# A change to a kernel

A Trainium2 kernel in raw Bass. Each change is traced through the code before it is run; then its result is given, and at the end why.

## The inputs

The reference program's inputs, by name, type and shape:

~~~text
L0_attn_hidden_states: float32 [1, 1024, 256]
L0_attn_Wq: float32 [256, 2048]
L0_attn_Wk: float32 [256, 2048]
L0_attn_Wv: float32 [256, 2048]
L0_attn_Wo: float32 [2048, 256]
L0_ffn_router_weight: float32 [16, 256]
L0_ffn_router_bias: float32 [16]
L0_ffn_gate_up_proj: float32 [16, 256, 512]
L0_ffn_gate_up_proj_bias: float32 [16, 512]
L0_ffn_down_proj: float32 [16, 256, 256]
L0_ffn_down_proj_bias: float32 [16, 256]
L1_attn_Wk: float32 [256, 256]
L1_attn_Wv: float32 [256, 256]
L1_attn_Wr: float32 [256, 256]
L1_attn_time_decay: float32 [256]
L1_ffn_gate_w: float32 [16, 256]
L1_ffn_w_gate: float32 [16, 256, 176]
L1_ffn_w_up: float32 [16, 256, 176]
L1_ffn_w_down: float32 [16, 176, 256]
L1_ffn_sw_gate: float32 [256, 352]
L1_ffn_sw_up: float32 [256, 352]
L1_ffn_sw_down: float32 [352, 256]
~~~

## The kernel

This version passes the check below. Parts that the changes do not touch are left out, as marked.

~~~python
from contextlib import ExitStack
import concourse.bass as bass
from concourse import mybir
F32 = mybir.dt.float32
F32R = mybir.dt.float32r
BF16 = mybir.dt.bfloat16
U32 = mybir.dt.uint32
ALU = mybir.AluOpType
ACT = mybir.ActivationFunctionType
AX_X = mybir.AxisListType.X
P = 128
T, H = 1024, 256
NT, KC = T // P, H // P
# ... lines 14 to 16 left out
HALF = WINDOW // 2
SCALE = HD ** -0.5
WIN = P + WINDOW
# ... lines 20 to 23 left out
EXPERTS, FD, TOPK = 16, 256, 4
# ... lines 25 to 27 left out
UNITS = (["sg0", "gate00", "up00", "gate10", "up10", "q1", "k1", "down00", "down10",
# ... lines 29 to 41 left out
ID = 176
IC = ID // 2
SD = 352
S_CHUNKS = [(0, 128), (128, 256), (256, 352)]
CAP = 128
GW = H + EXPERTS
NONE = 999.0
RING = ([(u, "dve") for u in ("wkT", "wvT", "wrT", "gwT", "xT00", "xT01", "xT10", "xT11", "logits")] +
# ... lines 50 to 55 left out
def after(i, per, n):
    return i * per + (per + n)
# ... lines 58 to 63 left out
def ring_reads(u, reader):
    return sum(r == reader for _, r in RING[:RNAMES.index(u) + 1])
def build(nc, x, wq, wk, wv, wo, rw, rb, gup, gub, dnp, dnb, l1, out):
    with ExitStack() as ctx:
        def sb(name, shape, dt=F32, c=ctx):
            return c.enter_context(nc.sbuf_tensor(name, shape, dt))
        def sem(name):
            return ctx.enter_context(nc.semaphore(name))
        ident = sb("ident", [P, P])
# ... lines 73 to 85 left out
        small = sb("small", [P, 8])
# ... lines 87 to 130 left out
        decay = sb("decay", [P, KC])
        xr = [sb(f"xr{n}", [P, NT, GW], F32R) for n in "hl"]
# ... lines 133 to 135 left out
        sgu_raw = sb("sgu_raw", [P, 2, KC, SD])
        sgu = [sb(f"sgu{n}", [P, 2, KC, SD], F32R) for n in "hl"]
# ... lines 138 to 143 left out
        xn2 = sb("xn2", [P, NT, H])
        ek = xn2[:].rearrange("p (c t) h -> p c (t h)", c=KC)
        av = sb("av", [P, KC, T])
        rT = sb("rT", [P, KC, T])
        den = sb("den", [P, KC, T])
# ... lines 149 to 151 left out
        tt2, gs2, mid = (room[:, n * ID:(n + 1) * ID] for n in range(3))
        xg = room[:, 3 * ID:3 * ID + GW]
# ... lines 154 to 156 left out
        before = sb("before", [P, P], BF16)
# ... lines 158 to 165 left out
        wsc = sb("wsc", [P, 1])
        xgT = [sb(f"xgT{n}", [P, KC, CAP], F32R) for n in "hl"]
        midT = [sb(f"midT{n}", [IC, 2, CAP], F32R) for n in "hl"]
        eo = [sb(f"eo{n}", [P, H], F32R) for n in "hl"]
        pm = [ctx.enter_context(nc.psum_tensor("stage", [P, 2, T], F32)),
              ctx.enter_context(nc.psum_tensor("ps_s", [P, 512], F32)),
              ctx.enter_context(nc.psum_tensor("ps_t", [P, 512], F32)),
              ctx.enter_context(nc.psum_tensor("ps_o", [P, T], F32))]
        stage, ps_s, ps_t, ps_o = pm
        y = stage[:].rearrange("p a (b h) -> p (a b) h", h=H)
        ring = [ps_s[:], ps_t[:], ps_o[:, 0:512], ps_o[:, 512:T]]
        ps_g, ps_x, ps_f, ps_b = ring
# ... lines 178 to 240 left out
        ring_act = sem("ring_act")
# ... lines 242 to 244 left out
        decay_ready = sem("decay_ready")
        ring_hi = sem("ring_hi")
        l1_w_hi = sem("l1_w_hi")
        l1_w_lo = sem("l1_w_lo")
# ... lines 249 to 252 left out
        st_tanh = sem("st_tanh")
        sgs_done = sem("sgs_done")
        smid_done = sem("smid_done")
        sT_hi = sem("sT_hi")
# ... lines 257 to 262 stand in the diff
        wraw_loaded = sem("wraw_loaded")
        pm_ready = sem("pm_ready")
        g_full = sem("g_full")
        xg_copied = sem("xg_copied")
        xt_full = sem("xt_full")
        xgt_hi = sem("xgt_hi")
        xgt_lo = sem("xgt_lo")
        sb_full = sem("sb_full")
        pmt_ready = sem("pmt_ready")
        f1_full = sem("f1_full")
        tanh2_done = sem("tanh2_done")
        gs2_done = sem("gs2_done")
        mid_ready = sem("mid_ready")
        mt_full = sem("mt_full")
        mt_hi = sem("mt_hi")
        mt_lo = sem("mt_lo")
        f2_full = sem("f2_full")
        eo_hi = sem("eo_hi")
        eo_lo = sem("eo_lo")
        sc_done = sem("sc_done")
        ew_loaded = [sem(f"ew_loaded{b}") for b in range(2)]
        ew_hi = sem("ew_hi")
        ew_lo = sem("ew_lo")
        wsc_ready = sem("wsc_ready")
        block = ctx.enter_context(nc.Block())
        def k_windows(t_out, src):
            a = src[:, 0:T]
            mid = bass.AP(a.tensor, a.offset + P - HALF, [list(a.ap[0]), [P, NT - 2], [1, WIN]])
# ... lines 291 to 303 left out
        def _(sp):
# ... lines 305 to 308 left out
            sp.dma_start(rb_bc[:], rb.rearrange("(a e) -> a e", a=1).broadcast_to([P, EXPERTS])).then_inc(small_in, 16)
# ... lines 310 to 323 left out
            for n, w in enumerate((l1["sw_gate"], l1["sw_up"])):
                sp.dma_start(sgu_raw[:, n, :, :], w.rearrange("(k p) n -> p k n", p=P)).then_inc(l1_loaded, 16)
# ... lines 326 to 328 left out
            def load(e, b):
                for n, w in enumerate((l1["w_gate"], l1["w_up"])):
                    sp.dma_start(eg_raw[:, b, :, n, :], w[e].rearrange("(k p) n -> p k n", p=P)).then_inc(ew_loaded[b], 16)
                sp.dma_start(ed_raw[:, b, :, :], l1["w_down"][e].rearrange("(c p) n -> p c n", p=IC)).then_inc(ew_loaded[b], 16)
# ... lines 333 to 342 left out
        def _(pool):
            seq = 0
            def step(ins):
                nonlocal seq
                ins.then_inc(pool_seq, 1)
                seq += 1
                pool.wait_ge(pool_seq, seq)
# ... lines 350 to 381 left out
            def lows(i, n0, pieces):
                for n, piece in enumerate(pieces):
                    pool.wait_ge(w_hi, after(i, NW, n0 + n + 1))
                    nc.gpsimd.tensor_tensor(piece[1], piece[2], piece[0].bitcast(F32), ALU.subtract).then_inc(w_lo, 1)
                pool.wait_ge(w_lo, after(i, NW, n0 + len(pieces)))
            for s_, per in ((w_lo, 4), (h0_lo, 2)):
                pool.sem_inc(s_, per)
# ... lines 389 to 431 left out
            def weights_lo(i, b):
                pool.wait_ge(ew_hi, after(i, 2, b + 1))
# ... lines 434 to 440 left out
        def _(act):
            for s_, per in ((qkv_hi, 8 - NEXT), (exp_done, NS), (stage_read_act, NA), (pt_hi, NP), (tanh_done, 4),
                            (h_hi, 4), (out_hi, 3), (w_hi, 4)):
                act.sem_inc(s_, per)
            act.wait_ge(sqrt_done, 1)
            nc.scalar.activation(sd[:, 1], sd[:, 0], ACT.Sqrt).then_inc(sqrt_done, 1)
            for k in range(KC):
                act.wait_ge(xnT_full, k + 1)
                nc.scalar.activation(xT[0][:, k, HALF:HALF + T], stage[:, k, :], ACT.Copy).then_inc(xT_hi, 1)
            act.wait_ge(small_T, 1)
            nc.scalar.activation(rwT[0][:], ps_s[:, 0:KC * EXPERTS].rearrange("p (k e) -> p k e", k=KC),
                                 ACT.Copy).then_inc(small_hi, 1)
            def split_hi(i, n, piece):
                nc.scalar.activation(piece[0], piece[2], ACT.Copy).then_inc(w_hi, 1)
# ... lines 455 to 474 left out
            def v_hi(i, v):
# ... lines 476 to 480 left out
                nc.scalar.activation(vp[0][:, a:b, :], src, ACT.Copy).then_inc(qkv_hi, 1)
# ... lines 482 to 492 left out
            def body(i, more):
                def up_bias(c, j):
                    return ebias[:, 1, c, bass.ds(i * 2 + j, 1)]
                def exps(j, s):
# ... lines 497 to 499 left out
                    nc.scalar.activation(pr[:, n % 2, 0:KW], sm[:, n % 2, :], ACT.Exp, bias=nm[:, n % 2:n % 2 + 1],
                                         scale=-1.0, accum_out=rs[:, n % 2:n % 2 + 1]).then_inc(exp_done, 1)
# ... lines 502 to 508 left out
                def tanh(j, c):
                    act.wait_ge(stage_read_dve, read_dve(i, f"gate{c}{j}"))
                    act.wait_ge(h_ready, after(i, 4, 2 * j + c))
                    nc.scalar.activation(ff[:, 1], ff[:, 0], ACT.Tanh, scale=ALPHA / 2).then_inc(tanh_done, 1)
                def up(j, c):
                    act.wait_ge(stage_full, full(i, f"up{c}{j}"))
                    act.wait_ge(*((h0_lo, after(i, 2, j + 1)) if c else (h1_lo, after(i, 2, j))))
                    nc.scalar.activation(ff[:, 2], stage_of(f"up{c}{j}"), ACT.Identity,
                                         bias=up_bias(c, j), scale=0.5).then_inc(stage_read_act, 1)
                def hidden_hi(j, c):
# ... lines 519 to 521 left out
                    nc.scalar.activation(hh[0][:, c], ff[:, 2], ACT.Copy).then_inc(h_hi, 1)
                def probs_hi(n):
                    act.wait_ge(pt_full, after(i, NP, n + 1))
                    act.wait_ge(pv_done, after(i, NP, n - 1))
                    nc.scalar.activation(pT[0][:, n % 2, :], ps_t[:, 0:2 * P], ACT.Copy).then_inc(pt_hi, 1)
                def head(j):
# ... lines 528 to 562 left out
                    if j == 1:
                        act.wait_ge(pt_full, after(i, NP, NP))
                        nc.scalar.activation(pgT[:, :, 0, :], ps_t[:, 0:VT * GR].rearrange("p (t g) -> p t g", t=VT),
                                             ACT.Copy).then_inc(pt_hi, 1)
# ... lines 567 to 569 left out
                    nc.scalar.activation(oT[0][:, j, GLOBALS:T], ps_o[:, GLOBALS:T], ACT.Copy).then_inc(out_hi, 1)
                def global_outputs():
                    act.wait_ge(pv_done, after(i, NP, NP))
                    nc.scalar.activation(og[:], ps_s[0:2 * GR, 0:2 * HD], ACT.Copy).then_inc(og_copied, 1)
                    if more:
# ... lines 575 to 577 left out
                    nc.scalar.activation(oT[0][:, :, 0:GLOBALS],
                                         ps_t[:, 0:2 * GLOBALS].rearrange("p (j c) -> p j c", j=2), ACT.Copy)\
                        .then_inc(out_hi, 1)
                    if more:
                        v_hi(i, 2)
                        v_hi(i, 3)
                head(0)
                head(1)
                global_outputs()
# ... lines 587 to 593 stand in the diff
                nc.scalar.activation(dst, src, ACT.Copy).then_inc(ring_hi, 1)
            for n, u in enumerate(("wkT", "wvT", "wrT")):
                ring_hi_of(u, kvrT[0][:, n], ring_of(u).rearrange("p (k e) -> p k e", k=KC))
            ring_hi_of("gwT", gwT[0][:], ring_of("gwT")[:, 0:KC * EXPERTS].rearrange("p (k e) -> p k e", k=KC))
# ... lines 598 to 600 left out
            nc.scalar.activation(decay[:], td[:], ACT.Exp).then_inc(decay_exp, 1)
            act.wait_ge(decay_exp, 1)
            nc.scalar.activation(decay[:], decay[:], ACT.Exp, scale=-1.0).then_inc(decay_ready, 1)
# ... lines 604 to 607 left out
            for g in range(2):
                nc.scalar.activation(sgu[0][:, g], sgu_raw[:, g], ACT.Copy).then_inc(l1_w_hi, 1)
            for h in range(2):
                nc.scalar.activation(xr[0][:, 4 * h:4 * h + 4, 0:H], xn2[:, 4 * h:4 * h + 4, :], ACT.Copy)\
                    .then_inc(rows_hi, 1)
# ... lines 613 to 615 left out
            for c in range(KC):
                for u, func, dst in (("k", ACT.Exp, ek), ("v", ACT.Copy, av), ("r", ACT.Copy, rT)):
                    for h in range(2):
                        act.wait_ge(ring_full, RNAMES.index(f"{u}{c}{h}") + 1)
                        if u == "k" and c == 0 and h == 0:
                            act.wait_ge(rows_lo, 2)
                        nc.scalar.activation(dst[:, c, h * 512:(h + 1) * 512], ring_of(f"{u}{c}{h}"), func)\
                            .then_inc(ring_act, 1)
            nc.scalar.activation(sdw[0][:, 0:2], sd_raw[:, 0:2], ACT.Copy)
            nc.scalar.activation(sdw[0][0:SD - 2 * P, 2], sd_raw[0:SD - 2 * P, 2], ACT.Copy).then_inc(l1_w_hi, 1)
            def expert_hi(i, b):
                act.wait_ge(ew_loaded[b], i * 48 + 48)
                act.wait_ge(f2_full, after(i, 2, b - 1))
                nc.scalar.activation(egw[0][:, b], eg_raw[:, b], ACT.Copy)
                nc.scalar.activation(edw[0][:, b], ed_raw[:, b], ACT.Copy).then_inc(ew_hi, 1)
            for n in range(7):
                c, h = n // 2, n % 2
                if n < 6:
# ... lines 634 to 637 left out
                    nc.scalar.activation(st[0:w, n % 2], ring_of(f"sg{c}{h}")[0:w, :], ACT.Tanh, scale=0.5)\
                        .then_inc(st_tanh, 1)
                if n >= 1:
                    c, h = (n - 1) // 2, (n - 1) % 2
                    w = S_CHUNKS[c][1] - S_CHUNKS[c][0]
                    act.wait_ge(smid_done, n)
                    nc.scalar.activation(sT[0][0:w, c, h * 512:(h + 1) * 512], st[0:w, (n - 1) % 2], ACT.Copy)\
# ... lines 645 to 660 stand in the diff
                    else:
                        act.wait_ge(ew_loaded[0], i * 48 + 96)
# ... lines 663 to 678 stand in the diff
                step2(i, 0, False)
                step2(i, 1, False)
            step2(EXPERTS // 2 - 1, 0, False)
            step2(EXPERTS // 2 - 1, 1, True)
        @block.tensor
        def _(pe):
            for s_, per in ((stage_full, NU - NEXT - LATE), (scores_full, NS), (pt_full, NP), (pv_done, NP)):
                pe.sem_inc(s_, per)
            def three(out_, a, b, start, stop):
                nc.tensor.matmul(out_, a[0], b[0], start=start, stop=False, skip_group_check=True)
                nc.tensor.matmul(out_, a[0], b[1], start=False, stop=False, skip_group_check=True)
                return nc.tensor.matmul(out_, a[1], b[0], start=False, stop=stop, skip_group_check=True)
# ... lines 691 to 702 left out
            for s in range(2):
                for c in range(2):
                    col = KC * EXPERTS + (2 * s + c) * EXPERTS
# ... lines 706 to 716 left out
            def stage_free(i, u):
                n = UNITS.index(u) - 2
                last, i_ = UNITS[n], (i if n >= 0 else i - 1)
                pe.wait_ge(*((stage_read_act, read_act(i_, last)) if last in BY_ACT
# ... lines 721 to 759 left out
            def body(i, more):
# ... lines 761 to 793 left out
                def transposed(n):
                    pe.wait_ge(p_norm, after(i, NS, n + 1))
                    pe.wait_ge(pt_lo, after(i, NP, n))
                    for b in range(2):
                        ins = nc.tensor.transpose(ps_t[:, b * P:(b + 1) * P], pr[:, n % 2, b * P:(b + 1) * P],
                                                  ident[:])
                    ins.then_inc(pt_full, 1)
# ... lines 801 to 871 left out
                for q in range(2):
                    u = f"wo{q}"
                    stage_free(i, u)
                    for t in range(4):
                        tt = 4 * q + t
                        for j in range(2):
                            ins = three(stage_of(u)[:, t * H:(t + 1) * H],
                                        [oT[n][:, j, tt * P:(tt + 1) * P] for n in range(2)],
                                        [wow[n][:, j, :] for n in range(2)], j == 0, j == 1)
                    ins.then_inc(stage_full, 1)
# ... lines 882 to 889 stand in the diff
                if n >= 0:
                    last, reader = RING[n]
                    pe.wait_ge(ring_act if reader == "act" else ring_dve, ring_reads(last, reader))
            pe.wait_ge(stage_read_dve, read_dve(PAIRS - 1, "wo1"))
            pe.wait_ge(l1_loaded, 9 * 16)
            for n, u in enumerate(("wkT", "wvT", "wrT")):
                for k in range(KC):
                    for c in range(KC):
                        ins = nc.tensor.transpose(ring_of(u)[:, k * H + c * P:k * H + (c + 1) * P],
                                                  kvr_raw[:, n, c, k * P:(k + 1) * P], ident[:])
                ins.then_inc(ring_full, 1)
            for k in range(KC):
                ins = nc.tensor.transpose(ring_of("gwT")[:, k * EXPERTS:(k + 1) * EXPERTS], gw_raw[:, k * P:(k + 1) * P],
                                          ident[0:EXPERTS, 0:EXPERTS])
# ... lines 904 to 914 left out
            pe.wait_ge(ring_dve, ring_reads("xT11", "dve"))
# ... lines 916 to 947 left out
            pe.wait_ge(l1_w_lo, 2)
# ... lines 949 to 962 left out
            pe.wait_ge(l1_w_lo, 3)
# ... lines 964 to 967 left out
            def gather(b, half):
                for t in range(4 * half, 4 * half + 4):
                    for n in range(2):
                        ins = nc.tensor.matmul(ps_g[:, 0:GW], pmat[:, b, t, :], xr[n][:, t, :],
                                               start=t == 0 and n == 0, stop=t == NT - 1 and n == 1,
                                               skip_group_check=True)
                return ins
            def scatter(b, half):
                for t in range(4 * half, 4 * half + 4):
                    for n in range(2):
                        ins = nc.tensor.matmul(y[:, t, :], pmT[:, b, t * P:(t + 1) * P], eo[n][:],
                                               start=False, stop=False, skip_group_check=True)
# ... lines 980 to 988 stand in the diff
                    pe.wait_ge(pmt_ready, after(i, 4, 2 * b + h))
# ... lines 990 to 1030 stand in the diff
                step2(i, 0, False, False)
                step2(i, 1, False, False)
            step2(EXPERTS // 2 - 1, 0, False, False)
# ... lines 1034 to 1040 stand in the diff
                    for c in range(KC):
                        ins = nc.tensor.matmul(y[:, t, c * P:(c + 1) * P], av[:, c, t * P:(t + 1) * P], ident[:],
                                               start=False, stop=t % 2 == 1 and c == KC - 1, skip_group_check=True)
                ins.then_inc(y_done, 1)
        @block.vector
        def _(dve):
            for s_, per in ((stage_read_dve, ND - NEXT - LATE), (smax_done, NS), (p_norm, NS), (recip_done, NS),
                            (gmin_done, 2), (grecip_done, 2), (pg_ready, 2), (pt_lo, NP), (out_lo, 3), (clip_done, 4),
                            (glu_done, 4), (h_ready, 4), (h1_lo, 2)):
                dve.sem_inc(s_, per)
            seq = 0
            def step(ins):
                nonlocal seq
                ins.then_inc(vseq, 1)
                seq += 1
                dve.wait_ge(vseq, seq)
# ... lines 1057 to 1065 left out
            def layer_norm(xn, sq):
# ... lines 1067 to 1072 left out
                V.tensor_scalar(sd[:, 0], mv[:, :, 1], EPS, None, ALU.add).then_inc(sqrt_done, 1)
# ... lines 1074 to 1079 left out
                for t in range(NT):
                    V.tensor_scalar(xn[:, t, :], acc[:, t, :], mv[:, t, 0:1], sd[:, 2, t:t + 1],
                                    ALU.subtract, ALU.mult).then_inc(xn_ready, 1)
            dve.wait_ge(x_in, 16)
            layer_norm(xn, 2)
            for k in range(KC):
                dve.wait_ge(xT_hi, k + 1)
                V.tensor_tensor(xT[1][:, k, HALF:HALF + T], stage[:, k, :],
                                xT[0][:, k, HALF:HALF + T].bitcast(F32), ALU.subtract).then_inc(xT_lo, 1)
            dve.wait_ge(small_hi, 1)
            V.tensor_tensor(rwT[1][:], ps_s[:, 0:KC * EXPERTS].rearrange("p (k e) -> p k e", k=KC),
                            rwT[0][:].bitcast(F32), ALU.subtract).then_inc(rwT_ready, 1)
# ... lines 1092 to 1124 left out
            V.tensor_tensor(topw[:], top8[:, :, 0:TOPK], top8[:, :, 0:1].broadcast_to([P, NT, TOPK]),
                            ALU.subtract).then_inc(top_sub, 1)
# ... lines 1127 to 1140 left out
            V.memset(small[:, 0:1], 0.0).then_inc(scores_ready, 1)
# ... lines 1142 to 1148 left out
            def body(i, more):
                def smax(j, s):
# ... lines 1151 to 1154 left out
                    V.tensor_tensor_reduce(sm[:, n % 2, :], ps_s[:, 0:KW],
                                           mask[:, 0 if s == 0 else 2 if s == NT - 1 else 1, :],
                                           1.0, 3e38, ALU.add, ALU.min, nm[:, n % 2:n % 2 + 1]).then_inc(smax_done, 1)
                def normalise(n):
                    dve.wait_ge(exp_done, after(i, NS, n + 1))
                    V.reciprocal(rr[:, n % 2:n % 2 + 1], rs[:, n % 2:n % 2 + 1]).then_inc(recip_done, 1)
                    dve.wait_ge(recip_done, after(i, NS, n + 1))
                    V.tensor_scalar(pr[:, n % 2, 0:KW], pr[:, n % 2, 0:KW], rr[:, n % 2:n % 2 + 1], None,
                                    ALU.mult).then_inc(p_norm, 1)
                def probs_lo(n):
                    dve.wait_ge(pt_hi, after(i, NP, n + 1))
                    V.tensor_tensor(pT[1][:, n % 2, :], ps_t[:, 0:2 * P], pT[0][:, n % 2, :].bitcast(F32),
                                    ALU.subtract).then_inc(pt_lo, 1)
# ... lines 1168 to 1171 left out
                def global_normalise(j):
                    rows = slice(HALF * j, HALF * j + GLOBALS)
                    dve.wait_ge(stage_read_act, read_act(i, f"sg{j}"))
                    V.reciprocal(gr[rows, 0:1], gs[rows, 0:1]).then_inc(grecip_done, 1)
                    dve.wait_ge(grecip_done, after(i, 2, j + 1))
                    V.tensor_scalar(pg[rows, HALF:HALF + T], pg[rows, HALF:HALF + T], gr[rows, 0:1], None,
                                    ALU.mult).then_inc(pg_ready, 1)
                def gate(j, c):
                    dve.wait_ge(stage_full, full(i, f"gate{c}{j}"))
                    V.tensor_scalar(ff[:, 0], stage_of(f"gate{c}{j}"), ebias[:, 0, c, bass.ds(i * 2 + j, 1)], LIMIT,
                                    ALU.add, ALU.min)\
                        .then_inc(stage_read_dve, 1 + NEXT if j == 1 and c == 1 and not more else 1)
                def glu(j, c):
                    dve.wait_ge(tanh_done, after(i, 4, 2 * j + c + 1))
                    V.scalar_tensor_tensor(ff[:, 1], ff[:, 1], 1.0, ff[:, 0], ALU.add, ALU.mult).then_inc(glu_done, 1)
# ... lines 1187 to 1190 left out
                def hidden(j, c):
                    dve.wait_ge(glu_done, after(i, 4, 2 * j + c + 1))
                    dve.wait_ge(clip_done, after(i, 4, 2 * j + c + 1))
                    V.tensor_tensor(ff[:, 2], ff[:, 2], ff[:, 1], ALU.mult).then_inc(h_ready, 1)
                def hidden_lo(j):
                    dve.wait_ge(h_hi, after(i, 4, 2 * j + 2))
                    V.tensor_tensor(hh[1][:, 1], ff[:, 2], hh[0][:, 1].bitcast(F32), ALU.subtract).then_inc(h1_lo, 1)
                def head(j):
# ... lines 1199 to 1226 left out
                    if j == 1:
                        dve.wait_ge(pt_hi, after(i, NP, NP))
                        V.tensor_tensor(pgT[:, :, 1, :], ps_t[:, 0:VT * GR].rearrange("p (t g) -> p t g", t=VT),
                                        pgT[:, :, 0, :].bitcast(F32), ALU.subtract).then_inc(pt_lo, 1)
                    dve.wait_ge(out_hi, after(i, 3, j + 1))
                    V.tensor_tensor(oT[1][:, j, GLOBALS:T], ps_o[:, GLOBALS:T], oT[0][:, j, GLOBALS:T].bitcast(F32),
                                    ALU.subtract).then_inc(out_lo, 1)
# ... lines 1234 to 1250 left out
                V.tensor_tensor(oT[1][:, :, 0:GLOBALS], ps_t[:, 0:2 * GLOBALS].rearrange("p (j c) -> p j c", j=2),
                                oT[0][:, :, 0:GLOBALS].bitcast(F32), ALU.subtract).then_inc(out_lo, 1)
                if more:
# ... lines 1254 to 1257 left out
                for q in range(2):
                    dve.wait_ge(stage_full, full(i, f"wo{q}"))
                    V.tensor_tensor(acc[:, 4 * q:4 * q + 4, :], acc[:, 4 * q:4 * q + 4, :],
                                    stage_of(f"wo{q}").rearrange("p (t h) -> p t h", h=H), ALU.add)\
                        .then_inc(stage_read_dve, 1)
# ... lines 1263 to 1270 stand in the diff
            V.memset(x2T[0][:, :, 0:1].bitcast(F32), 0.0)
            V.memset(slotT[:], 0.0)
            V.memset(x2T[1][:, :, 0:1].bitcast(F32), 0.0).then_inc(zeros2, 1)
            def ring_lo(u, dst, src, hi):
                dve.wait_ge(ring_hi, [v for v, r in RING if r == "dve"].index(u) + 1)
                V.tensor_tensor(dst, src, hi.bitcast(F32), ALU.subtract).then_inc(ring_dve, 1)
            for n, u in enumerate(("wkT", "wvT", "wrT")):
                ring_lo(u, kvrT[1][:, n], ring_of(u).rearrange("p (k e) -> p k e", k=KC), kvrT[0][:, n])
            ring_lo("gwT", gwT[1][:], ring_of("gwT")[:, 0:KC * EXPERTS].rearrange("p (k e) -> p k e", k=KC), gwT[0][:])
            for k in range(KC):
# ... lines 1281 to 1286 stand in the diff
            dve.wait_ge(ring_dve, ring_reads("logits", "dve"))
            for t in range(NT):
                V.max(top8[:, t, :], lg[:, t, :])
            step(V.memset(small[:, 0:1], 0.0))
            V.tensor_tensor(topw[:], top8[:, :, 0:TOPK], top8[:, :, 0:1].broadcast_to([P, NT, TOPK]), ALU.subtract)
            V.tensor_tensor(alls[:], lg[:], top8[:, :, 0:1].broadcast_to([P, NT, EXPERTS]),
# ... lines 1293 to 1303 stand in the diff
            step(V.reciprocal(rsum[:], rsum[:]))
            step(V.tensor_tensor(topw[:], topw[:], rsum[:].unsqueeze(2).broadcast_to([P, NT, TOPK]), ALU.mult))
            step(V.tensor_reduce(rsum[:], topw[:], AX_X, ALU.add))
            step(V.tensor_scalar(rsum[:], rsum[:], 1e-20, None, ALU.add))
            step(V.reciprocal(rsum[:], rsum[:]))
            step(V.tensor_tensor(topw[:], topw[:], rsum[:].unsqueeze(2).broadcast_to([P, NT, TOPK]), ALU.mult))
            for n in range(TOPK):
                one, weighted = (chosen, w16) if n == 0 else (onehot, alls)
                step(V.tensor_tensor(one[:], iota16[:].unsqueeze(1).broadcast_to([P, NT, EXPERTS]),
                                     topif[:, :, n:n + 1].broadcast_to([P, NT, EXPERTS]), ALU.is_equal))
                step(V.tensor_tensor(weighted[:], one[:], topw[:, :, n:n + 1].broadcast_to([P, NT, EXPERTS]), ALU.mult))
                if n:
                    V.tensor_tensor(chosen[:], chosen[:], onehot[:], ALU.add)
                    step(V.tensor_tensor(w16[:], w16[:], alls[:], ALU.add))
            V.tensor_copy(chosen_b[:], chosen[:]).then_inc(chosen_ready, 1)
# ... lines 1319 to 1327 stand in the diff
                                   -NONE, chosen[:], ALU.add, ALU.mult).then_inc(ring_dve, 1)
            dve.wait_ge(ring_dve, ring_reads("pos", "dve"))
            V.tensor_scalar(slot[:], slot[:], NONE, None, ALU.add).then_inc(slots_ready, 1)
            def shared_lo(n):
# ... lines 1332 to 1335 left out
                V.tensor_tensor(sT[1][0:w, c, h * 512:(h + 1) * 512], st[0:w, n % 2], hi.bitcast(F32), ALU.subtract)\
                    .then_inc(sT_lo, 1)
            def shared_unit(n):
# ... lines 1339 to 1341 left out
                V.scalar_tensor_tensor(st[0:w, n % 2], st[0:w, n % 2], 1.0, ring_of(f"sg{c}{h}")[0:w, :],
                                       ALU.add, ALU.mult).then_inc(ring_dve, 1)
                dve.wait_ge(ring_dve, ring_reads(f"sg{c}{h}", "dve"))
                dve.wait_ge(ring_full, RNAMES.index(f"su{c}{h}") + 1)
                V.scalar_tensor_tensor(st[0:w, n % 2], st[0:w, n % 2], 0.5, ring_of(f"su{c}{h}")[0:w, :],
                                       ALU.mult, ALU.mult).then_inc(ring_dve, 1)
                dve.wait_ge(ring_dve, ring_reads(f"su{c}{h}", "dve"))
                V.memset(small[:, 1:2], 0.0).then_inc(smid_done, 1)
# ... lines 1350 to 1353 left out
            dve.wait_ge(l1_w_hi, 3)
            V.tensor_tensor(sdw[1][:, 0:2], sd_raw[:, 0:2], sdw[0][:, 0:2].bitcast(F32), ALU.subtract)
            V.tensor_tensor(sdw[1][0:SD - 2 * P, 2], sd_raw[0:SD - 2 * P, 2], sdw[0][0:SD - 2 * P, 2].bitcast(F32),
                            ALU.subtract).then_inc(l1_w_lo, 1)
# ... lines 1358 to 1363 left out
            def slot_matrix(e, b):
                row = slot[:, e, :] if isinstance(e, int) else slot[:, bass.ds(e, 1), :].rearrange("p a t -> p (a t)")
                V.tensor_tensor(pmat[:, b], iota_c[:].unsqueeze(1).broadcast_to([P, NT, CAP]),
                                row.unsqueeze(2).broadcast_to([P, NT, CAP]), ALU.is_equal).then_inc(pm_ready, 1)
            dve.wait_ge(slots_ready, 1)
            slot_matrix(0, 0)
            for n in (4, 5):
                shared_unit(n)
# ... lines 1372 to 1422 stand in the diff
                                ALU.add).then_inc(out_ready, 1)
_INS = ['L0_attn_hidden_states', 'L0_attn_Wq', 'L0_attn_Wk', 'L0_attn_Wv', 'L0_attn_Wo', 'L0_ffn_router_weight',
        'L0_ffn_router_bias', 'L0_ffn_gate_up_proj', 'L0_ffn_gate_up_proj_bias', 'L0_ffn_down_proj',
# ... lines 1426 to 1442 left out
~~~

## The check

Each version is built for the chip and then run in the instruction-level simulator with its race detector on. The run must end, and the outputs must be finite and agree with the reference within bounds. A version can fail by a data race, a semaphore race, a deadlock, NaN or inf, wrong values, a read of memory that it has not written, or a refusal by the build. The simulator fills memory that was never written with NaN and refuses most reads of bytes that still belong to an earlier tile.

## Change 1, to the kernel above

~~~diff
--- before.py
+++ after.py
@@ -257,6 +257,7 @@
         sT_lo = sem("sT_lo")
         rows_hi = sem("rows_hi")
         rows_lo = sem("rows_lo")
+        rden_done = sem("rden_done")
         rw_ready = sem("rw_ready")
         y_done = sem("y_done")
         out_ready = sem("out_ready")
@@ -587,7 +588,7 @@
             with act.Fori(0, PAIRS - 1) as i:
                 body(i, True)
             body(PAIRS - 1, False)
-            for s_ in (xg_copied, xgt_hi, tanh2_done, mt_hi, eo_hi, ew_hi):
+            for s_ in (tanh2_done, mt_hi, eo_hi, ew_hi):
                 act.sem_inc(s_, 2)
             def ring_hi_of(u, dst, src):
                 act.wait_ge(ring_full, RNAMES.index(u) + 1)
@@ -645,16 +646,20 @@
                         .then_inc(sT_hi, 1)
                 if n == 1:
                     expert_hi(0, 0)
+            def rows_copy(count):
+                act.wait_ge(g_full, count)
+                nc.scalar.activation(xg[:], ps_g[:, 0:GW], ACT.Copy).then_inc(xg_copied, 1)
+            def rows_hi_parts(count):
+                act.wait_ge(xt_full, count)
+                nc.scalar.activation(xgT[0][:], ps_x[:, H:2 * H].rearrange("p (k c) -> p k c", k=KC), ACT.Copy)\
+                    .then_inc(xgt_hi, 1)
+            rows_copy(1)
+            rows_hi_parts(1)
             def step2(i, b, last):
                 n = b + 1
-                act.wait_ge(g_full, after(i, 2, n))
-                act.wait_ge(xt_full, after(i, 2, b))
-                act.wait_ge(wsc_ready, after(i, 2, b))
-                nc.scalar.activation(xg[:], ps_g[:, 0:GW], ACT.Copy).then_inc(xg_copied, 1)
-                act.wait_ge(xt_full, after(i, 2, n))
-                act.wait_ge(f1_full, after(i, 2, b))
-                nc.scalar.activation(xgT[0][:], ps_x[:, 0:H].rearrange("p (k c) -> p k c", k=KC), ACT.Copy)\
-                    .then_inc(xgt_hi, 1)
+                act.wait_ge(f1_full, after(i, 2, n))
+                act.wait_ge(gs2_done, after(i, 2, b))
+                nc.scalar.activation(tt2[:], ps_f[:, 0:ID], ACT.Tanh, scale=0.5).then_inc(tanh2_done, 1)
                 if not last:
                     if b == 0:
                         expert_hi(i, 1)
@@ -663,16 +668,17 @@
                         act.wait_ge(f2_full, after(i, 2, 1))
                         nc.scalar.activation(egw[0][:, 0], eg_raw[:, 0], ACT.Copy)
                         nc.scalar.activation(edw[0][:, 0], ed_raw[:, 0], ACT.Copy).then_inc(ew_hi, 1)
-                act.wait_ge(f1_full, after(i, 2, n))
-                act.wait_ge(gs2_done, after(i, 2, b))
-                nc.scalar.activation(tt2[:], ps_f[:, 0:ID], ACT.Tanh, scale=0.5).then_inc(tanh2_done, 1)
-                act.wait_ge(mt_full, after(i, 2, n))
+                    act.wait_ge(wsc_ready, i * 2 + n)
+                    rows_copy(i * 2 + (n + 1))
+                act.wait_ge(xt_full, i * 2 + (n + 1))
                 act.wait_ge(f2_full, after(i, 2, b))
-                nc.scalar.activation(midT[0][:], ps_x[0:IC, 0:2 * CAP].rearrange("p (c t) -> p c t", c=2), ACT.Copy)\
-                    .then_inc(mt_hi, 1)
+                nc.scalar.activation(midT[0][:], ps_x[0:IC, 0:2 * CAP].rearrange("p (c t) -> p c t", c=2),
+                                     ACT.Copy).then_inc(mt_hi, 1)
+                if not last:
+                    rows_hi_parts(i * 2 + (n + 1))
                 act.wait_ge(f2_full, after(i, 2, n))
-                act.wait_ge(sc_done, after(i, 2, b))
-                nc.scalar.activation(eo[0][:], ps_f[:, 0:H], ACT.Copy).then_inc(eo_hi, 1)
+                act.wait_ge(sc_done, after(i, 2, n))
+                nc.scalar.activation(eo[0][:], ps_g[:, 0:H], ACT.Copy).then_inc(eo_hi, 1)
             step2(0, 0, False)
             step2(0, 1, False)
             with act.Fori(1, EXPERTS // 2 - 1) as i:
@@ -882,8 +888,7 @@
             with pe.Fori(0, PAIRS - 1) as i:
                 body(i, True)
             body(PAIRS - 1, False)
-            for s_, per in ((g_full, 2), (xt_full, 2), (sb_full, 4), (f1_full, 2), (mt_full, 2), (f2_full, 2),
-                            (sc_done, 2)):
+            for s_, per in ((sb_full, 4), (f1_full, 2), (f2_full, 2), (sc_done, 2)):
                 pe.sem_inc(s_, per)
             def ring_free(u):
                 n = RNAMES.index(u) - 4
@@ -980,9 +985,15 @@
                 return ins
             pe.wait_ge(ring_dve, ring_reads(RNAMES[-1], "dve"))
             pe.wait_ge(rows_lo, 3)
-            pe.wait_ge(pm_ready, after(0, 2, 1))
+            def rows_transposed():
+                for k in range(KC):
+                    ins = nc.tensor.transpose(ps_x[:, H + k * P:H + (k + 1) * P], xg[:, k * P:(k + 1) * P], ident[:])
+                return ins
+            pe.wait_ge(pm_ready, 1)
             gather(0, 0)
             gather(0, 1).then_inc(g_full, 1)
+            pe.wait_ge(xg_copied, 1)
+            rows_transposed().then_inc(xt_full, 1)
             def step2(i, b, first, last):
                 n = b + 1
                 def slots_row(h):
@@ -990,41 +1001,38 @@
                     pe.sem_inc(held, 1)
                     nc.tensor.matmul(ps_b, sel[:, bass.ds(i * 2 + b, 1), :].rearrange("p a c -> p (a c)"),
                                      slotT[:, h * 512:(h + 1) * 512], start=True, stop=True).then_inc(sb_full, 1)
-                pe.wait_ge(xg_copied, after(i, 2, n))
-                pe.wait_ge(mt_lo, after(i, 2, b))
-                for k in range(KC):
-                    ins = nc.tensor.transpose(ps_x[:, k * P:(k + 1) * P], xg[:, k * P:(k + 1) * P], ident[:])
-                ins.then_inc(xt_full, 1)
-                slots_row(0)
-                pe.wait_ge(eo_lo, after(i, 2, b))
-                if not first:
-                    pe.wait_ge(pmt_ready, after(i, 4, 2 * b))
-                    scatter(1 - b, 0)
-                pe.wait_ge(xgt_lo, after(i, 2, n))
+                pe.wait_ge(xgt_lo, i * 2 + n)
                 pe.wait_ge(ew_lo, i * 2 + (b + 2))
                 for k in range(KC):
                     ins = three(ps_f[:, 0:2 * ID], [xgT[m][:, k, :] for m in range(2)],
                                 [egw[m][:, b, k].rearrange("p g n -> p (g n)") for m in range(2)], k == 0, k == KC - 1)
                 ins.then_inc(f1_full, 1)
+                slots_row(0)
+                pe.wait_ge(eo_lo, after(i, 2, b))
+                if not last:
+                    pe.wait_ge(pm_ready, i * 2 + (n + 1))
+                    gather(1 - b, 0)
+                    gather(1 - b, 1).then_inc(g_full, 1)
+                if not first:
+                    pe.wait_ge(pmt_ready, after(i, 4, 2 * b))
+                    scatter(1 - b, 0)
+                pe.wait_ge(mid_ready, after(i, 2, n))
+                for c in range(2):
+                    ins = nc.tensor.transpose(ps_x[0:IC, c * CAP:(c + 1) * CAP], mid[:, c * IC:(c + 1) * IC], ident[:])
+                if not last:
+                    pe.wait_ge(xg_copied, i * 2 + (n + 1))
+                    ins = rows_transposed()
+                ins.then_inc(xt_full, 1)
                 slots_row(1)
                 if not first:
                     scatter(1 - b, 1).then_inc(sc_done, 1)
                 else:
                     pe.sem_inc(sc_done, 1)
-                pe.wait_ge(mid_ready, after(i, 2, n))
-                for c in range(2):
-                    ins = nc.tensor.transpose(ps_x[0:IC, c * CAP:(c + 1) * CAP], mid[:, c * IC:(c + 1) * IC], ident[:])
-                ins.then_inc(mt_full, 1)
-                if not last:
-                    pe.wait_ge(pm_ready, after(i, 2, n + 1))
-                    gather(1 - b, 0)
                 pe.wait_ge(mt_lo, after(i, 2, n))
                 for c in range(2):
-                    ins = three(ps_f[:, 0:H], [midT[m][:, c, :] for m in range(2)],
+                    ins = three(ps_g[:, 0:H], [midT[m][:, c, :] for m in range(2)],
                                 [edw[m][:, b, c, :] for m in range(2)], c == 0, c == 1)
                 ins.then_inc(f2_full, 1)
-                if not last:
-                    gather(1 - b, 1).then_inc(g_full, 1)
             step2(0, 0, True, False)
             step2(0, 1, False, False)
             with pe.Fori(1, EXPERTS // 2 - 1) as i:
@@ -1034,7 +1042,7 @@
             step2(EXPERTS // 2 - 1, 1, False, True)
             pe.wait_ge(eo_lo, after(EXPERTS // 2 - 1, 2, 2))
             pe.wait_ge(pmt_ready, after(EXPERTS // 2 - 1, 4, 4))
-            pe.wait_ge(rw_ready, 2)
+            pe.wait_ge(rw_ready, EXPERTS)
             for h in range(2):
                 scatter(1, h)
                 for t in range(4 * h, 4 * h + 4):
@@ -1263,8 +1271,7 @@
             with dve.Fori(0, PAIRS - 1) as i:
                 body(i, True)
             body(PAIRS - 1, False)
-            for s_, per in ((pm_ready, 2), (xgt_lo, 2), (pmt_ready, 4), (gs2_done, 2), (mid_ready, 2), (mt_lo, 2),
-                            (eo_lo, 2), (wsc_ready, 2)):
+            for s_, per in ((pmt_ready, 4), (gs2_done, 2), (mid_ready, 2), (mt_lo, 2), (eo_lo, 2)):
                 dve.sem_inc(s_, per)
             dve.wait_ge(stage_read_dve, read_dve(PAIRS - 1, "wo1"))
             layer_norm(xn2, 4)
@@ -1281,6 +1288,13 @@
                 for h in range(2):
                     cols = slice(1 + h * 512, 1 + (h + 1) * 512)
                     ring_lo(f"xT{k}{h}", x2T[1][:, k, cols], ring_of(f"xT{k}{h}"), x2T[0][:, k, cols])
+            for h in range(2):
+                dve.wait_ge(rows_hi, h + 1)
+                V.tensor_tensor(xr[1][:, 4 * h:4 * h + 4, 0:H], xn2[:, 4 * h:4 * h + 4, :],
+                                xr[0][:, 4 * h:4 * h + 4, 0:H].bitcast(F32), ALU.subtract).then_inc(rows_lo, 1)
+            for g in range(2):
+                dve.wait_ge(l1_w_hi, g + 1)
+                V.tensor_tensor(sgu[1][:, g], sgu_raw[:, g], sgu[0][:, g].bitcast(F32), ALU.subtract).then_inc(l1_w_lo, 1)
             dve.wait_ge(ring_full, RNAMES.index("logits") + 1)
             V.tensor_copy(lg[:], ring_of("logits")[:, 0:NT * EXPERTS].rearrange("p (t e) -> p t e", t=NT))\
                 .then_inc(ring_dve, 1)
@@ -1293,11 +1307,7 @@
                             ALU.subtract).then_inc(l1_sub, 1)
             for t in range(NT):
                 V.max_index(topi[:, t, :], top8[:, t, :], lg[:, t, :])
-            for h in range(2):
-                dve.wait_ge(rows_hi, h + 1)
-                V.tensor_tensor(xr[1][:, 4 * h:4 * h + 4, 0:H], xn2[:, 4 * h:4 * h + 4, :],
-                                xr[0][:, 4 * h:4 * h + 4, 0:H].bitcast(F32), ALU.subtract).then_inc(rows_lo, 1)
-            dve.wait_ge(rows_lo, 2)
+            step(V.memset(small[:, 0:1], 0.0))
             step(V.tensor_copy(topif[:], topi[:, :, 0:TOPK]))
             dve.wait_ge(l1_exp, 1)
             step(V.tensor_reduce(rsum[:], alls[:], AX_X, ALU.add))
@@ -1319,9 +1329,16 @@
             step(V.tensor_copy(xr[0][:, :, H:GW], w16[:]))
             V.tensor_tensor(xr[1][:, :, H:GW], w16[:], xr[0][:, :, H:GW].bitcast(F32), ALU.subtract)\
                 .then_inc(rows_lo, 1)
-            for g in range(2):
-                dve.wait_ge(l1_w_hi, g + 1)
-                V.tensor_tensor(sgu[1][:, g], sgu_raw[:, g], sgu[0][:, g].bitcast(F32), ALU.subtract).then_inc(l1_w_lo, 1)
+            def recurrence(c):
+                dve.wait_ge(ring_act, ring_reads(f"r{c}1", "act"))
+                w = decay[:, c:c + 1].broadcast_to([P, T])
+                V.tensor_tensor_scan(den[:, c], w, ek[:, c], 0.0, ALU.mult, ALU.add)
+                step(V.tensor_tensor(av[:, c], av[:, c], ek[:, c], ALU.mult))
+                step(V.tensor_tensor_scan(ek[:, c], w, av[:, c], 0.0, ALU.mult, ALU.add))
+                V.tensor_scalar(den[:, c], den[:, c], 1e-8, None, ALU.add)
+                step(V.tensor_tensor(ek[:, c], ek[:, c], rT[:, c], ALU.mult))
+            dve.wait_ge(decay_ready, 1)
+            recurrence(0)
             dve.wait_ge(ring_full, RNAMES.index("pos") + 1)
             slot_te = slot[:].rearrange("p e t -> p t e")
             V.scalar_tensor_tensor(slot_te, ring_of("pos")[:, 0:NT * EXPERTS].rearrange("p (t e) -> p t e", t=NT),
@@ -1372,51 +1389,55 @@
                 if n == 5:
                     shared_lo(4)
             shared_lo(5)
-            dve.wait_ge(ring_act, ring_reads("r11", "act"))
-            dve.wait_ge(decay_ready, 1)
-            for c in range(KC):
-                w = decay[:, c:c + 1].broadcast_to([P, T])
-                V.tensor_tensor_scan(den[:, c], w, ek[:, c], 0.0, ALU.mult, ALU.add)
-                step(V.tensor_tensor(av[:, c], av[:, c], ek[:, c], ALU.mult))
-                step(V.tensor_tensor_scan(ek[:, c], w, av[:, c], 0.0, ALU.mult, ALU.add))
-                step(V.tensor_scalar(den[:, c], den[:, c], 1e-8, None, ALU.add))
-                step(V.reciprocal(den[:, c], den[:, c]))
-                step(V.tensor_tensor(ek[:, c], ek[:, c], rT[:, c], ALU.mult))
-                V.tensor_tensor(av[:, c], ek[:, c], den[:, c], ALU.mult).then_inc(rw_ready, 1)
-            def step2(i, b, last):
+            recurrence(1)
+            slot_matrix(1, 1)
+            def slot_weights(col, count):
+                dve.wait_ge(xg_copied, count)
+                V.tensor_scalar(wsc[:], xg[:, col], 0.5, None, ALU.mult).then_inc(wsc_ready, 1)
+            def rows_lo_parts(count):
+                dve.wait_ge(xgt_hi, count)
+                V.tensor_tensor(xgT[1][:], ps_x[:, H:2 * H].rearrange("p (k c) -> p k c", k=KC),
+                                xgT[0][:].bitcast(F32), ALU.subtract).then_inc(xgt_lo, 1)
+            slot_weights(slice(H, H + 1), 1)
+            rows_lo_parts(1)
+            def step2(i, b, more, last):
                 n = b + 1
-                dve.wait_ge(xg_copied, after(i, 2, n))
-                V.tensor_scalar(wsc[:], xg[:, bass.ds(i * 2 + (H + b), 1)], 0.5, None, ALU.mult).then_inc(wsc_ready, 1)
-                dve.wait_ge(xgt_hi, after(i, 2, n))
-                V.tensor_tensor(xgT[1][:], ps_x[:, 0:H].rearrange("p (k c) -> p k c", k=KC), xgT[0][:].bitcast(F32),
-                                ALU.subtract).then_inc(xgt_lo, 1)
-                if not last:
-                    dve.wait_ge(g_full, after(i, 2, b))
-                    slot_matrix(i * 2 + (b + 1), 1 - b)
                 def transposed(h):
                     dve.wait_ge(sb_full, after(i, 4, 2 * b + h + 1))
-                    dve.wait_ge(sc_done, after(i, 2, b - 1))
+                    dve.wait_ge(sc_done, after(i, 2, b))
                     V.tensor_scalar(pmT[:, b, h * 512:(h + 1) * 512], ps_b, iota_p[:, 0:1], None, ALU.is_equal)\
                         .then_inc(pmt_ready, 1)
                 transposed(0)
                 dve.wait_ge(tanh2_done, after(i, 2, n))
                 V.scalar_tensor_tensor(gs2[:], tt2[:], 1.0, ps_f[:, 0:ID], ALU.add, ALU.mult).then_inc(gs2_done, 1)
                 dve.wait_ge(gs2_done, after(i, 2, n))
-                dve.wait_ge(wsc_ready, after(i, 2, n))
-                dve.wait_ge(mt_full, after(i, 2, b))
+                dve.wait_ge(wsc_ready, i * 2 + n)
+                dve.wait_ge(xt_full, i * 2 + n)
                 V.scalar_tensor_tensor(mid[:], gs2[:], wsc[:, 0:1], ps_f[:, ID:2 * ID], ALU.mult, ALU.mult)\
                     .then_inc(mid_ready, 1)
-                transposed(1)
+                if more:
+                    dve.wait_ge(g_full, i * 2 + n)
+                    slot_matrix(i * 2 + (b + 2), b)
+                if not last:
+                    dve.wait_ge(mid_ready, after(i, 2, n))
+                    slot_weights(bass.ds(i * 2 + (H + b + 1), 1), i * 2 + (n + 1))
                 dve.wait_ge(mt_hi, after(i, 2, n))
                 V.tensor_tensor(midT[1][:], ps_x[0:IC, 0:2 * CAP].rearrange("p (c t) -> p c t", c=2),
                                 midT[0][:].bitcast(F32), ALU.subtract).then_inc(mt_lo, 1)
+                if not last:
+                    rows_lo_parts(i * 2 + (n + 1))
+                transposed(1)
+                cols = bass.ds(i * P, P)
+                V.reciprocal(den[:, b, cols], den[:, b, cols]).then_inc(rden_done, 1)
+                dve.wait_ge(rden_done, i * 2 + n)
+                V.tensor_tensor(av[:, b, cols], ek[:, b, cols], den[:, b, cols], ALU.mult).then_inc(rw_ready, 1)
                 dve.wait_ge(eo_hi, after(i, 2, n))
-                V.tensor_tensor(eo[1][:], ps_f[:, 0:H], eo[0][:].bitcast(F32), ALU.subtract).then_inc(eo_lo, 1)
+                V.tensor_tensor(eo[1][:], ps_g[:, 0:H], eo[0][:].bitcast(F32), ALU.subtract).then_inc(eo_lo, 1)
             with dve.Fori(0, EXPERTS // 2 - 1) as i:
-                step2(i, 0, False)
-                step2(i, 1, False)
-            step2(EXPERTS // 2 - 1, 0, False)
-            step2(EXPERTS // 2 - 1, 1, True)
+                step2(i, 0, True, False)
+                step2(i, 1, True, False)
+            step2(EXPERTS // 2 - 1, 0, False, False)
+            step2(EXPERTS // 2 - 1, 1, False, True)
             for q in range(2):
                 dve.wait_ge(y_done, q + 1)
                 V.tensor_tensor(acc[:, 4 * q:4 * q + 4, :], acc[:, 4 * q:4 * q + 4, :], y[:, 4 * q:4 * q + 4, :],
~~~

### Trace

1. Hunks in order.
- New semaphore `rden_done`.
- Act: pre-increments of `xg_copied`, `xgt_hi` dropped.
- Act: prologue `rows_copy(1)`, `rows_hi_parts(1)` (reads `ps_x[:, H:2H]`); Tanh first; next expert's `xg` copied mid-step; `mt_full` waits become `xt_full`; `eo[0]` from `ps_g`.
- PE: pre-increments of `g_full`, `xt_full`, `mt_full` dropped; prologue `rows_transposed`.
- PE step2: f1, slots_row(0), gathers, scatter, both transposes under one `xt_full`, f2 into `ps_g`; final `rw_ready` wait 16.
- DVE: pre-increments of `pm_ready`, `xgt_lo`, `wsc_ready` dropped; `xr[1]`, `sgu[1]` lows earlier; `rows_lo` wait replaced by a memset step; `recurrence(0)` early.
- DVE: `recurrence(1)`, `slot_matrix(1, 1)`, prologue, reordered step2, reciprocal and `av` per 128 columns.

2. Counts. With e = 2i+b, n = b+1: `after(i,2,n)` = e+3, `after(i,2,b)` = e+2, `i*2+n` = e+1, `i*2+(n+1)` = e+2. Unpadded: `g_full`, `xt_full`, `xg_copied`, `xgt_hi`, `xgt_lo`, `wsc_ready` are 1 after the prologue and e+2 after step e (`xt_full` also at e=15: 17). `pm_ready`: 1, 2, then e+3 for e ≤ 13, final 16; PE needs e+2 for e ≤ 14, at most 16. Padded: f1, f2, tanh2, gs2, mid, mt, eo, `sc_done` reach e+3 in step e. `rw_ready` ends at 16, matching `EXPERTS`. `rden_done` e+1 matches its wait. `mt_full` has no printed use left.

3. Can step 0 block? PE f1 needs `xgt_lo` 1 (DVE prologue) and `ew_lo` 2, as before. slots_row(0) needs `pmt_ready` ≥ 4 (padding). DVE transposed(0): `sb_full` 5, `sc_done` 2. Gather needs `pm_ready` 2. Act Tanh, expert_hi(0,1), `wsc_ready` 1, `g_full` 2, copy. DVE gs2, mid (`xt_full` 1), slot_matrix(2,0) on `g_full` 1, slot_weights on `xg_copied` 2. PE transposes, `xt_full` 2; slots_row(1) needs `pmt_ready` 5, given by transposed(0). Act midT, xgT; DVE lows, transposed(1); f2; eo. Every wait has an earlier producer. Step 1: slots_row(0) needs `pmt_ready` 6, given before DVE's `eo_hi` wait in step 0; transposed(0) needs `sc_done` 3, given in step 0. At e=15 the `last` branches match on all three engines. Act's weight waits are `f2_full` e+1 and `ew_loaded`; the SP and Pool lines are left out. The move of the weight copy behind Tanh adds only an f1(e) dependence, and f1(e) needs weights of e alone.

4. Bank `ps_g`. Gather(e+1) waits `eo_lo` e+2, so both eo reads of e−1 are done. Act's `xg` copy waits `g_full` e+2. f2(e) overwrites it after PE's `xg_copied` e+2 wait; at e=15 there is no gather and the `eo_lo` wait covers it. eo reads wait `f2_full`, `eo_hi`. One access at a time.

5. Bank `ps_f`. f1(e+1) against DVE's mid(e): PE waited `mid_ready` e+3 in step e. Tanh, gs2, mid are chained by `tanh2_done`, `gs2_done`. `tt2` rewrite waits `gs2_done` e+2. Ordered.

6. Bank `ps_x`, previous readers. Mid transposes of step e against midT lo(e−1): `mt_lo` waited in step e−1. Against xgT(e) reads: `xgt_lo` e+1 at the step's top. `xg` rewrite: Act's `xt_full` wait of step e−1 (or the prologue) covers the transposes, `wsc_ready` e+1 covers DVE's read. The PE side is covered.

7. Bank `ps_x`, two readers. `ps_x` is `ps_t`, [P, 512] fp32, one 2 KiB bank; columns 0:256 and 256:512 lie in it. Act in step e:
`activation(midT[0], ps_x[0:IC, 0:2*CAP]).then_inc(mt_hi, 1)`, then `rows_hi_parts(e+2)`, whose only wait is `xt_full` e+2, already met, and which reads `ps_x[:, H:2*H]` on all 128 partitions.
DVE: `wait_ge(mt_hi, e+3)`, then `tensor_tensor(midT[1], ps_x[0:IC, 0:2*CAP], ...)` on partitions 0 to 87.
Does anything order DVE's midT lo against Act's xgT hi? Both are released by the completion of midT hi. Act waits on no `mt_lo`; DVE waits on `xgt_hi` only afterwards, in `rows_lo_parts`. By then DVE has passed slot_weights (`xg_copied`, earlier on Act), so it can be standing at `mt_hi`. The Trainium skill, "PSUM — Partial Sum Buffer", states that any two engines on one bank and quadrant at once raise a collision, ScalarE read with VectorE read included, and with disjoint columns too. Quadrants 0 to 2 are shared. In the earlier code the two uses were separated by PE waits on `mt_lo` and `xgt_lo`; the merge removes that. The pair is unordered at e=0 and on each step to e=14.

8. `xgT[0]` rewrite against f1(e): Act waited `f1_full` e+3. `xgT[1]`: DVE follows `xgt_hi`. `midT[0]` waits `f2_full` e+2. `eo[0]` waits `sc_done` e+3, the scatter of e−1. `wsc` rewrite waits `mid_ready`. `mid` rewrite waits `xt_full` e+1, the transposes of e−1. These close.

9. `pmat[:, b]`. slot_matrix(e+2, b) overwrites what gather(e) read, signalled at `g_full` e+1; the wait is e+1. Index range: i ≤ 6 gives at most 15. `slot_matrix(1,1)` is the first write of slot 1. `xg` column H+e+1 ≤ 271 < GW = 272.

10. `pmT[:, b]` written in step e, last read by scatter of e−2 in step e−1, `sc_done` e+2; the wait was raised to that. Scatter(1−b, 1) follows the `pmt_ready` wait for both halves. `ps_b` alternates through `sb_full`/`pmt_ready`.

11. Recurrence. The `den` scan has no increment, and the next-but-one instruction overwrites `ek`; the same pair stands behind `step(av*ek)`, a later instruction on DVE's in-order queue. The `den` add is unwaited but followed by a `step`. How the race detector treats an unsignalled instruction behind a later wait is not printed; the topw/alls pair and max followed by a memset step use the same construction, which leaves this possible only. `ek` aliases `xn2`: Act's first Exp waits `rows_lo` 2, now given earlier. `recurrence(0)` waits `ring_act` for r01 before "pos" is read; RING's middle is left out, so whether k00 to r01 need the "pos" slot released cannot be traced. Columns i*128, i = 0..7, b = 0, 1 cover all of `den`. PE's final read of `av` waits for 16.

12. Moved lows. `rows_hi` and `l1_w_hi` ≤ 2 come from Act lines 608 to 612, ahead of which lie omitted lines 598 to 607 and 613 to 615. If the `l1_exp` activation stood before them, DVE would block before `l1_sub`; those lines are left out, so no cycle is shown.

13. Weighing. Counts agree and no cycle appears in the printed lines; steps 11 and 12 leave a deadlock open only through omitted lines. The printed fault is step 7: Act's read of `ps_x[:, H:2H]` and DVE's read of `ps_x[0:IC, 0:256]` in one bank with no semaphore between them, from the first expert on, independent of schedule. The forecast is a PSUM bank conflict reported as a data race; a pass would need the detector to ignore read-against-read in a bank.

Verdict before the run: it fails with a data race (chance of passing: 30 in 100).

### Result

The version failed with a data race.

~~~text
PsumBankConflict: PSUM bank conflict (core 0): DVE READ(ps_t) and the earlier Activation READ(ps_t) both use PSUM bank 5, partitions 0-31, and nothing orders them: the earlier instruction is Activation instruction #658 and engine DVE is only synchronized with Activation instructions through #657.
Prior Instruction I-1076 : ACT Activation wait:S[xt_full]>=2 out=[dt.float32r@xgTh_set:[[256, 128], [1, 256]]] in=[dt.float32@ps_t_set+256:[[512, 128], [1, 256]], 0, 1, 0] func=ActivationFunctionType.Copy  update:S[xgt_hi]++1
Current Instruction I-4849 : DVE TensorTensor wait:S[mt_hi]>=R[DVE_tmp_4821] out=[dt.float32r@midTl_set:[[256, 88], [1, 256]]] in=[dt.float32@ps_t_set:[[512, 88], [1, 256]], dt.float32@midTh_set:[[256, 88], [1, 256]]] op=AluOpType.subtract  update:S[mt_lo]++1
~~~

## Trying a fix

Step 7 of the trace found it. Activation #658 is `rows_hi_parts`, released by `xt_full` 2, reading `ps_t_set+256`; the DVE TensorTensor on `mt_hi` reads columns 0:256 of bank 5, synchronized only through #657, the midT copy. The Act read must wait for that DVE read's `mt_lo`.

~~~diff
--- before.py
+++ after.py
@@ -676,4 +676,5 @@
                                      ACT.Copy).then_inc(mt_hi, 1)
                 if not last:
+                    act.wait_ge(mt_lo, after(i, 2, n))
                     rows_hi_parts(i * 2 + (n + 1))
                 act.wait_ge(f2_full, after(i, 2, n))
~~~

`mt_lo` reaches e+3 only when DVE's midT low of step e completes, so Act's xgT read follows it; DVE's next read of the bank waits `xgt_hi`. DVE needs only `mt_hi` and the earlier `xg_copied` from Act before that increment, so no cycle appears. The prologue has no midT read, and step 15 skips the wait. The remaining risk is a later fault that the early stop hid, perhaps resting on left-out lines. Chance of passing: 84 in 100.

The patched version passed the check.

The pass confirms that the `mt_lo` wait closes the reported conflict; the patched version was not run on a chip. It cures the fault and gives up the overlap of the two reads. "The Act read must wait" is too strong: DVE could wait on `xgt_hi` first, or the rows could use `ps_f`. "DVE needs only `mt_hi` and the earlier `xg_copied`" is false: step e also needs Act's `tanh2_done`.

## Why change 1 failed

The Trainium skill, "PSUM — Partial Sum Buffer", gives the deciding rule: two engines on one bank and quadrant collide, read against read and disjoint columns included. Before the change, PE's `mt_lo` and `xgt_lo` waits kept the two uses of `ps_x` apart. A run on the chip would be harmed whenever the two reads overlap: that page reports status 1004 and wrong data for overlapping readers (not run).

The trace in hindsight. Step 7 decided it, and it also named what had protected the bank before. Its sentence "Both are released by the completion of midT hi" holds for DVE's read alone: Act's xgT read stands behind midT hi in Act's queue, and its only semaphore wait is `xt_full`, as the same step says.

Step 13's "independent of schedule" is true of the missing order, which holds on every schedule; on the chip the collision also needs the two reads to overlap in time.

Step 12 misplaces lines: 613 to 615 stand behind lines 608 to 612, not ahead of them, and 601 to 603 are printed, so only 598 to 600 and 604 to 607 are left out just ahead. Step 3's `f2_full` e+1 holds when e is the expert whose weights are copied; counted by the step that issues the copy it is e+2.

Steps 3, 11 and 12 rested on left-out lines (SP and Pool weight waits, the middle of `RING`, the place of the `l1_exp` activation). The patched version adds one wait on Act and leaves the recurrence and the moved lows as the change made them, so its pass settles those doubts about deadlock and the unsignalled `den` scan, for the simulator only. Step 13's doubt is settled too: the detector does flag read against read.

To carry over. When a change lets two results share one PSUM bank, whatever their columns, list every TensorE, ScalarE and VectorE access to that bank. For each pair on two engines whose partitions share a quadrant, reads included, find the wait or chain of waits that orders them. An Act instruction issued right after the one whose increment releases DVE is not covered by that increment.
